# Graph-attention layernorm: packed input loads, uneven row groups, accumulator copies moved to ScalarE, and the last group's leaky term and epilogue moved to VectorE

A Trainium2 kernel in raw Bass, reviewed for correctness before it was run.

## The reference

~~~python
import numpy as np
import jax
import jax.numpy as jnp
def _softmax(x, axis=-1):
    return jax.nn.softmax(x, axis=axis)
def _gelu(x):
    return jax.nn.gelu(x, approximate=True)
def _silu(x):
    return jax.nn.silu(x)
def _sigmoid(x):
    return jax.nn.sigmoid(x)
def _layernorm(x, axis=-1, eps=1e-05):
    m = jnp.mean(x, axis=axis, keepdims=True)
    v = jnp.var(x, axis=axis, keepdims=True)
    return (x - m) / jnp.sqrt(v + eps)
def _scatter_add(tgt, idx, src, axis=0):
    return tgt.at[idx].add(src)
def _segment_sum(src, seg, n):
    return jax.ops.segment_sum(src, seg, n)
kernel_name = 'mk_adj_resnorm_d1_adj_r2_fb9445'
def setup_inputs(seed: int=0):
    np.random.seed(seed)
    _w = jnp.asarray
    def _rec_inputs():
        import jax
        import jax.numpy as jnp
        _gk = jax.random.key(seed)
        x = -9.806e-05 + 1 * jax.random.normal(jax.random.fold_in(_gk, 1), (4096, 64), jnp.float32)
        _w = (1.0 + jnp.arange(4096, dtype=jnp.float32)) ** (-0.5)
        _w = _w / _w.mean()
        _pij = jnp.clip(0.000488281 * _w[:, None] * _w[None, :], 0.0, 1.0)
        _a = jax.random.uniform(jax.random.fold_in(_gk, 2), (4096, 4096)) < _pij
        adj = _a.astype(jnp.int32)
        return (x, adj)
    x, adj = _rec_inputs()
    def _L0_gnn_setup():
        import jax, jax.numpy as jnp
        import numpy as np
        ALPHA = 0.2
        NEG_BIG = -9000000000000000.0
        key = jax.random.key(seed)
        k1, k2, k3, k4, k5 = jax.random.split(key, 5)
        N, M, F_in, F_out = (4096, 4096, 64, 64)
        item_embs = jax.random.normal(k1, (N, F_in), dtype=jnp.float32)
        entity_embs = jax.random.normal(k2, (M, F_in), dtype=jnp.float32)
        adj = jax.random.randint(k3, (N, M), 0, 2, dtype=jnp.int32)
        W = jax.random.normal(k4, (F_in, F_out), dtype=jnp.float32)
        a = jax.random.normal(k5, (2 * F_out, 1), dtype=jnp.float32)
        return {'item_embs': item_embs, 'entity_embs': entity_embs, 'adj': adj, 'W': W, 'a': a}
    _L0_gnn_all = _L0_gnn_setup()
    _L0_gnn_in = {k: v for k, v in _L0_gnn_all.items() if k in ('entity_embs', 'W', 'a')}
    del _L0_gnn_all
    return {'x': x, 'adj': adj, 'L0_gnn_entity_embs': _L0_gnn_in['entity_embs'], 'L0_gnn_W': _L0_gnn_in['W'], 'L0_gnn_a': _L0_gnn_in['a']}
def reference(x, adj, L0_gnn_entity_embs, L0_gnn_W, L0_gnn_a):
    import jax
    import jax.numpy as jnp
    def _L0_gnn_ref(item_embs, entity_embs, adj, W, a):
        import jax, jax.numpy as jnp
        import numpy as np
        ALPHA = 0.2
        NEG_BIG = -9000000000000000.0
        F_out = W.shape[1]
        Wh = item_embs @ W
        We = entity_embs @ W
        a1 = a[:F_out, 0]
        a2 = a[F_out:, 0]
        scores = (Wh @ a1)[:, None] + (We @ a2)[None, :]
        e = jnp.where(scores > 0, scores, ALPHA * scores)
        e = jnp.where(adj > 0, e, NEG_BIG)
        attention = jax.nn.softmax(e, axis=1)
        entity_emb_weighted = attention @ entity_embs
        h_prime = entity_emb_weighted + item_embs
        return jax.nn.elu(h_prime)
    x = _layernorm(x + _L0_gnn_ref(x, L0_gnn_entity_embs, adj, L0_gnn_W, L0_gnn_a), axis=-1)
    return x
_drawn_inputs = setup_inputs
def setup_inputs(seed=0):
    import zlib
    import numpy as np
    out = dict(_drawn_inputs(seed))
    spreads = {}
    factors = {}
    for name, (base, spread) in spreads.items():
        noise = np.random.default_rng([zlib.crc32(name.encode()), seed]).standard_normal(out[name].shape)
        drawn = base * np.exp(spread * noise) if base else spread * noise
        out[name] = jnp.asarray(drawn.astype(out[name].dtype))
    for name, factor in factors.items():
        out[name] = (out[name] * factor).astype(out[name].dtype)
    return out
~~~

## The kernel before

This version passed the check below.

~~~python
import numpy as np
import concourse.bass as bass
from concourse import mybir
from contextlib import ExitStack
P = 128
N, M, F = 4096, 4096, 64
SIZES = (4, 8, 8, 8, 4)
T = max(SIZES)
NG = len(SIZES)
TILE0 = [sum(SIZES[:g]) for g in range(NG)]
NT = N // P
NB = M // P
H = M // 2
HB = NB // 2
HALVES = [(g, f, t) for g in range(NG) for f in range(2) for t in range(SIZES[g])]
RING = 28
AHEAD = 4
SLOTS = 4
PARTS = 6
SUM_BLOCKS = 7
LAG = 4
FA = F + 1
ALPHA = 0.2
BIG = 8192.0
EPS = 1e-5
def attention_layernorm(nc, x, adj, ent, xT, entT, wT, aT, out):
    fp32, bf16, i32 = mybir.dt.float32, mybir.dt.bfloat16, mybir.dt.int32
    ALU, ACT, AX = mybir.AluOpType, mybir.ActivationFunctionType, mybir.AxisListType
    def rows(a, g):
        part = a[P * TILE0[g]:P * (TILE0[g] + SIZES[g]), :]
        return part.rearrange("(p t) m -> p t m", p=P)
    ctx = ExitStack()
    with ctx:
        def sb(name, shape, dt):
            return ctx.enter_context(nc.sbuf_tensor(name, shape, dt))
        def sem(name):
            return ctx.enter_context(nc.semaphore(name))
        mask = sb("mask", [P, RING, H], bf16)
        qn = sb("qn", [P, M], bf16)
        found = sb("found", [P, H], bf16)
        pb = sb("pb", [P, N], fp32)
        ent_sb = sb("ent_sb", [P, NB, FA], fp32)
        x_sb = sb("x_sb", [P, T, F], fp32)
        leaky = sb("leaky", [P, SLOTS, P * T], fp32)
        wts = sb("wts", [P, SLOTS, P * T], fp32)
        diag = sb("diag", [P, 2, T, P], bf16)
        ident = sb("ident", [P, P], bf16)
        wT_sb = sb("wT_sb", [F, 2, F], fp32)
        aT_sb = sb("aT_sb", [F, 2], fp32)
        a_rep = sb("a_rep", [F, 2, P], fp32)
        wa_rep = sb("wa_rep", [P, 2, P], fp32)
        wa2_row = sb("wa2_row", [P, F], fp32)
        onesf = sb("onesf", [P, P], fp32)
        identf = sb("identf", [P, P], fp32)
        acc_sb = sb("acc_sb", [FA, P * T], fp32)
        qcol = sb("qcol", [P, NB], fp32)
        q_hi = sb("q_hi", [P, NB], fp32)
        q_lo = sb("q_lo", [P, NB], fp32)
        pcol = sb("pcol", [P, NT], fp32)
        qm = sb("qm", [P, 2], fp32)
        qg = sb("qg", [P, 2], fp32)
        margin = sb("margin", [P, 1], fp32)
        qabs = sb("qabs", [P, 1], fp32)
        qrange = sb("qrange", [P, 1], fp32)
        qmin_neg = sb("qmin_neg", [P, 1], fp32)
        qmin = sb("qmin", [P, 1], fp32)
        qinv = sb("qinv", [P, 1], fp32)
        qoff = sb("qoff", [P, 1], fp32)
        top = sb("top", [P, 2, NT], fp32)
        empty = sb("empty", [P, NT], fp32)
        st = sb("st", [P, 4, T], fp32)
        ent_sum = sb("ent_sum", [P, FA], fp32)
        h = sb("h", [P, T, FA], fp32)
        e = sb("e", [P, T, F], fp32)
        y = sb("y", [P, T, F], fp32)
        rinv = sb("rinv", [P, T], fp32)
        mean = sb("mean", [P, T], fp32)
        var = sb("var", [P, T], fp32)
        rstd = sb("rstd", [P, T], fp32)
        mhalf = sb("mhalf", [P, T], fp32)
        y_out = sb("y_out", [P, T, F], fp32)
        ent_wa2 = wts[:, 0:2, :].rearrange("p s (b f) -> p (s b) f", f=F)
        turned = mask[:, RING - 4:RING, :].rearrange("p t m -> p (t m)").bitcast(fp32)
        X = [ctx.enter_context(nc.psum_tensor(f"X{i}", [P, P * T], fp32)) for i in range(3)]
        acc = [ctx.enter_context(nc.psum_tensor(f"acc{i}", [P, 512], fp32)) for i in range(2)]
        bank = [X[i][:, 512 * k:512 * k + 512] for i in range(3) for k in range(2)] + [a[:, :] for a in acc]
        w_in = sem("w_in")
        turned_in = sem("turned_in")
        ent_in = sem("ent_in")
        adj_in = [sem(f"adj_in{i}") for i in range(AHEAD)]
        x_in = sem("x_in")
        out_done = sem("out_done")
        ident_done = sem("ident_done")
        const_done = sem("const_done")
        wa_zero = sem("wa_zero")
        wa_mm = sem("wa_mm")
        wa_done = sem("wa_done")
        rep_done = sem("rep_done")
        qcol_step = sem("qcol_step")
        qmax_done = sem("qmax_done")
        q_all = sem("q_all")
        q_step = sem("q_step")
        q_parts = sem("q_parts")
        scale_done = sem("scale_done")
        q_mm = sem("q_mm")
        p_mm = sem("p_mm")
        q_lo_rows = sem("q_lo_rows")
        q_hi_rows = sem("q_hi_rows")
        p_rows = sem("p_rows")
        pcol_mm = sem("pcol_mm")
        pcol_done = sem("pcol_done")
        sum_mm = sem("sum_mm")
        sum_done = sem("sum_done")
        top_done = sem("top_done")
        mask_done = sem("mask_done")
        st_step = sem("st_step")
        diag_done = sem("diag_done")
        x_done = sem("x_done")
        leaky_done = sem("leaky_done")
        z_done = sem("z_done")
        w_done = sem("w_done")
        w_used = sem("w_used")
        acc_free = sem("acc_free")
        sums_done = sem("sums_done")
        sums_free = sem("sums_free")
        ep_step = sem("ep_step")
        rinv_done = sem("rinv_done")
        att_done = sem("att_done")
        elu_step = sem("elu_step")
        elu_done = sem("elu_done")
        y_done = sem("y_done")
        block = ctx.enter_context(nc.Block())
        SUMS = LAG + 3
        passes = []
        for g in range(NG):
            passes += [(g, b) for b in range(SUMS)] + [(g - 1, None)] * (g > 0) + [(g, b) for b in range(SUMS, NB)]
        passes.append((NG - 1, None))
        place = {at: n for n, at in enumerate(passes)}
        def slot(g, b):
            return X[place[g, b] % len(X)]
        def searched(g, b):
            return 0 if g + 1 == NG else -(-(b + 1) * 2 * SIZES[g + 1] // NB)
        qneg = top[:, 0, 0:NB]
        def sums_at(t):
            return slice(512 * (t // 4) + FA * (t % 4), 512 * (t // 4) + FA * (t % 4) + FA)
        def cols(g):
            return P * SIZES[g]
        def blocks_before(n):
            g, f, _ = HALVES[n]
            return NB * g + HB * (f + 1)
        def halves_before(g):
            return 2 * TILE0[g]
        @block.sync
        def _(sp):
            sp.dma_start(wT_sb[:, 0, :], wT).then_inc(w_in, 16)
            sp.dma_start(wT_sb[:, 1, :], wT).then_inc(w_in, 16)
            sp.dma_start(aT_sb[:, :], aT).then_inc(w_in, 16)
            sp.dma_start(turned[0:F], entT).then_inc(turned_in, 16)
            sp.dma_start(turned[F:2 * F], xT).then_inc(turned_in, 16)
            sp.dma_start(x_sb[:, 0:SIZES[0], :], rows(x, 0)).then_inc(x_in, 16)
            for g in range(NG):
                sp.wait_ge(y_done, g + 1)
                sp.dma_start(rows(out, g), y_out[:, 0:SIZES[g], :]).then_inc(out_done, 16)
                if g + 1 < NG:
                    sp.dma_start(x_sb[:, 0:SIZES[g + 1], :], rows(x, g + 1)).then_inc(x_in, 16)
            sp.wait_ge(out_done, 16 * NG)
        @block.gpsimd
        def _(pool):
            pool.memset(ident[:, :], 0.0).then_inc(ident_done, 1)
            pool.memset(identf[:, :], 0.0).then_inc(ident_done, 1)
            pool.wait_ge(ident_done, 2)
            pool.affine_select(out=identf[:, :], in_=identf[:, :], compare_op=ALU.not_equal, fill=1.0,
                               base=0, pattern=[[-1, P]], channel_multiplier=1).then_inc(ident_done, 1)
            pool.affine_select(out=ident[:, :], in_=ident[:, :], compare_op=ALU.not_equal, fill=1.0,
                               base=0, pattern=[[-1, P]], channel_multiplier=1).then_inc(ident_done, 1)
            def load(n):
                g, f, t = HALVES[n]
                if n == RING - 4:
                    pool.wait_ge(pcol_mm, 2)
                if n >= RING and (n == RING or blocks_before(n - RING) != blocks_before(n - RING - 1)):
                    pool.wait_ge(x_done, blocks_before(n - RING))
                if n >= AHEAD:
                    pool.wait_ge(mask_done, n - AHEAD + 1)
                pool.dma_start(mask[:, n % RING, :], rows(adj, g)[:, t, H * f:H * f + H]).then_inc(adj_in[n % AHEAD], 16)
            chained = [0]
            def chain(ins):
                chained[0] += 1
                ins.then_inc(ep_step, 1)
                pool.wait_ge(ep_step, chained[0])
            def add_up(total, src, n):
                width = F // 2
                while width:
                    to = e[:, 0:n, 0:width] if width > 1 else total[:, 0:n].unsqueeze(2)
                    chain(pool.tensor_tensor(to, src[:, 0:n, 0:width], src[:, 0:n, width:2 * width], ALU.add))
                    src, width = e, width // 2
            def finish(g, part):
                n = SIZES[g]
                y_g, e_g, x_gr = y[:, 0:n, :], e[:, 0:n, :], x_sb[:, 0:n, :]
                small = lambda a: a[:, 0:n]
                spread = lambda a: a[:, 0:n].unsqueeze(2).to_broadcast([P, n, F])
                if part == 0:
                    pool.wait_ge(rinv_done, g + 1)
                    pool.wait_ge(x_in, 16 * (g + 1))
                    chain(pool.tensor_tensor(y_g, h[:, 0:n, 0:F], spread(rinv), ALU.mult))
                    pool.tensor_tensor(y_g, y_g, x_gr, ALU.add).then_inc(att_done, 1)
                elif part == 1:
                    pool.wait_ge(elu_done, g + 1)
                    chain(pool.tensor_tensor(y_g, y_g, e_g, ALU.add))
                    chain(pool.tensor_tensor(y_g, y_g, x_gr, ALU.add))
                elif part == 2:
                    add_up(mean, y, n)
                    chain(pool.tensor_scalar(small(mean), small(mean), 1.0 / F, 0.0, ALU.mult, ALU.add))
                elif part == 3:
                    chain(pool.tensor_tensor(y_g, y_g, spread(mean), ALU.subtract))
                    chain(pool.tensor_tensor(e_g, y_g, y_g, ALU.mult))
                elif part == 4:
                    add_up(var, e, n)
                    chain(pool.tensor_scalar(small(var), small(var), 1.0 / F, EPS, ALU.mult, ALU.add))
                    chain(pool.tensor_tensor(small(rstd), small(var), small(mhalf), ALU.pow))
                else:
                    if g >= 1:
                        pool.wait_ge(out_done, 16 * g)
                    pool.tensor_tensor(y_out[:, 0:n, :], y_g, spread(rstd), ALU.mult).then_inc(y_done, 1)
            pool.wait_ge(w_in, 48)
            pool.wait_ge(ent_in, 16)
            for n in range(AHEAD):
                load(n)
            pool.wait_ge(qmax_done, 2)
            pool.partition_all_reduce(qg[:, :], qm[:, :], P, bass.bass_isa.ReduceOp.max).then_inc(q_all, 1)
            parts = []
            for g in range(NG):
                first = halves_before(g + 2) + searched(g + 1, SUMS) - 1 + AHEAD if g + 2 < NG else len(HALVES)
                parts += [(first + (part and part + 1), g, part) for part in range(PARTS)]
            for n in range(AHEAD, len(HALVES)):
                load(n)
                while parts[0][0] == n:
                    finish(*parts.pop(0)[1:])
            for _, g, part in parts:
                finish(g, part)
        @block.scalar
        def _(act):
            act.dma_start(ent_sb[:, :, 0:F], ent.rearrange("(b p) f -> p b f", p=P)).then_inc(ent_in, 16)
            act.wait_ge(const_done, 2)
            act.activation(rstd[:, :], mhalf[:, :], ACT.Exp)
            act.wait_ge(scale_done, 1)
            for c in range(4, 8):
                act.wait_ge(q_mm, c + 1)
                act.activation(qn[:, 512 * c:512 * c + 512], bank[c], ACT.Identity, bias=qoff[:, :],
                               scale=qinv[:, :]).then_inc(q_hi_rows, 1)
            for c in range(8):
                act.wait_ge(p_mm, c + 1)
                act.activation(pb[:, 512 * c:512 * c + 512], bank[c], ACT.Copy).then_inc(p_rows, 1)
            act.wait_ge(p_rows, 8)
            act.wait_ge(q_parts, 1)
            def weights(g, b, c):
                part = wts[:, c, 0:cols(g)]
                act.wait_ge(z_done, NB * g + b + 1)
                act.activation(part, part, ACT.Exp, bias=q_lo[:, bass.ds(b, 1)]).then_inc(w_done, 1)
            def relus(g, b, c):
                act.activation(leaky[:, c, 0:cols(g)], pb[:, P * TILE0[g]:P * TILE0[g] + cols(g)], ACT.Relu,
                               bias=q_hi[:, bass.ds(b, 1)], scale=1 - ALPHA).then_inc(leaky_done, 1)
            def elu(g):
                y_g, e_g = y[:, 0:SIZES[g], :], e[:, 0:SIZES[g], :]
                act.wait_ge(att_done, g + 1)
                act.activation(e_g, y_g, ACT.Relu, scale=-1.0).then_inc(elu_step, 1)
                act.wait_ge(elu_step, 2 * g + 1)
                act.activation(e_g, e_g, ACT.Exp, scale=-1.0).then_inc(elu_step, 1)
                act.activation(y_g, y_g, ACT.Relu)
                act.wait_ge(elu_step, 2 * g + 2)
                act.activation(e_g, e_g, ACT.Copy, bias=-1.0).then_inc(elu_done, 1)
            def turns(g, first, last):
                with act.Fori(first, last) as v:
                    for c in range(SLOTS):
                        weights(g, SLOTS * v + c - SLOTS, c)
                        relus(g, SLOTS * v + c, c)
            for g in range(NG):
                for c in range(SLOTS):
                    if g:
                        weights(g - 1, NB - SLOTS + c, c)
                    relus(g, c, c)
                turns(g, 1, 3)
                if g:
                    elu(g - 1)
                turns(g, 3, NB // SLOTS)
            for c in range(SLOTS):
                weights(NG - 1, NB - SLOTS + c, c)
            elu(NG - 1)
        @block.vector
        def _(dve):
            def clamp(n):
                part = mask[:, n % RING, :]
                dve.wait_ge(adj_in[n % AHEAD], 16 * (n // AHEAD + 1))
                dve.tensor_scalar(part, part, 1.0, 0.0, ALU.min, ALU.max).then_inc(mask_done, 1)
            dve.memset(onesf[:, :], 1.0).then_inc(const_done, 1)
            dve.memset(mhalf[:, :], -0.5).then_inc(const_done, 1)
            dve.memset(wa_rep[:, :, :], 0.0).then_inc(wa_zero, 1)
            dve.memset(ent_sb[:, :, F:FA], 1.0).then_inc(const_done, 1)
            dve.wait_ge(const_done, 1)
            dve.wait_ge(w_in, 48)
            dve.tensor_tensor(a_rep[:, :, :], onesf[0:F, :].unsqueeze(1).to_broadcast([F, 2, P]),
                              aT_sb[:, :].unsqueeze(2).to_broadcast([F, 2, P]), ALU.mult).then_inc(rep_done, 1)
            dve.wait_ge(wa_mm, 1)
            dve.wait_ge(wa_zero, 1)
            dve.tensor_copy(wa_rep[0:F, 0, :], bank[0][0:F, P:2 * P]).then_inc(wa_done, 1)
            dve.tensor_copy(wa_rep[F:2 * F, 1, :], bank[0][F:2 * F, 0:P]).then_inc(wa_done, 1)
            dve.tensor_copy(wa2_row[:, :], bank[0][:, 2 * P:2 * P + F]).then_inc(wa_done, 1)
            dve.wait_ge(wa_done, 3)
            dve.wait_ge(ent_in, 16)
            dve.tensor_tensor(ent_wa2[:, :, :], ent_sb[:, :, 0:F], wa2_row[:, :].unsqueeze(1).to_broadcast([P, NB, F]),
                              ALU.mult).then_inc(qcol_step, 1)
            dve.wait_ge(qcol_step, 1)
            dve.tensor_reduce(qcol[:, :], ent_wa2[:, :, :], AX.X, ALU.add).then_inc(qcol_step, 1)
            dve.wait_ge(qcol_step, 2)
            dve.tensor_reduce(qm[:, 0:1], qcol[:, :], AX.X, ALU.max).then_inc(qmax_done, 1)
            dve.tensor_scalar(qneg, qcol[:, :], -1.0, None, ALU.mult).then_inc(q_step, 1)
            dve.wait_ge(q_step, 1)
            dve.tensor_reduce(qm[:, 1:2], qneg, AX.X, ALU.max).then_inc(qmax_done, 1)
            dve.tensor_scalar(q_hi[:, :], qcol[:, :], 1 - ALPHA, None, ALU.mult)
            dve.tensor_scalar(q_lo[:, :], qcol[:, :], ALPHA, None, ALU.mult).then_inc(q_parts, 1)
            dve.wait_ge(q_all, 1)
            dve.tensor_tensor(qabs[:, :], qg[:, 0:1], qg[:, 1:2], ALU.max)
            dve.tensor_tensor(qrange[:, :], qg[:, 0:1], qg[:, 1:2], ALU.add).then_inc(q_step, 1)
            dve.wait_ge(q_step, 2)
            dve.tensor_scalar(margin[:, :], qrange[:, :], 0.01, 1e-6, ALU.mult, ALU.add).then_inc(q_step, 1)
            dve.wait_ge(q_step, 3)
            dve.scalar_tensor_tensor(margin[:, :], qabs[:, :], 1e-4, margin[:, :], ALU.mult, ALU.add).then_inc(q_step, 1)
            dve.wait_ge(q_step, 4)
            dve.tensor_tensor(qmin_neg[:, :], qg[:, 1:2], margin[:, :], ALU.add)
            dve.scalar_tensor_tensor(qrange[:, :], margin[:, :], 2.0, qrange[:, :], ALU.mult, ALU.add).then_inc(q_step, 1)
            dve.wait_ge(q_step, 5)
            dve.reciprocal(qinv[:, :], qrange[:, :]).then_inc(q_step, 1)
            dve.tensor_scalar(qmin[:, :], qmin_neg[:, :], -1.0, None, ALU.mult)
            dve.wait_ge(q_step, 6)
            dve.tensor_tensor(qoff[:, :], qmin_neg[:, :], qinv[:, :], ALU.mult).then_inc(scale_done, 1)
            clamp(0)
            for i in range(2):
                dve.wait_ge(q_mm, 2 * i + 2)
                dve.tensor_scalar(qn[:, 1024 * i:1024 * i + 1024], X[i][:, :], qmin_neg[:, :], qinv[:, :], ALU.add,
                                  ALU.mult).then_inc(q_lo_rows, 1)
            dve.wait_ge(q_lo_rows, 2)
            def search(n):
                if n + 1 < len(HALVES):
                    clamp(n + 1)
                g, f, t = HALVES[n]
                dve.wait_ge(mask_done, n + 1)
                if n:
                    dve.wait_ge(top_done, n)
                dve.tensor_tensor_reduce(out=found[:, :], in0=mask[:, n % RING, :], in1=qn[:, H * f:H * f + H],
                                         scale=1.0, scalar=0.0, op0=ALU.mult, op1=ALU.max,
                                         accum_out=top[:, f, TILE0[g] + t:TILE0[g] + t + 1]).then_inc(top_done, 1)
            def make_diag(g):
                m = SIZES[g]
                s = slice(TILE0[g], TILE0[g] + m)
                n = 6 * g
                dve.wait_ge(top_done, halves_before(g) + 2 * m)
                dve.tensor_tensor(st[:, 3, 0:m], top[:, 0, s], top[:, 1, s], ALU.max).then_inc(st_step, 1)
                dve.wait_ge(st_step, n + 1)
                dve.tensor_scalar(empty[:, s], st[:, 3, 0:m], 0.0, None, ALU.is_le)
                dve.tensor_scalar(st[:, 0, 0:m], st[:, 3, 0:m], qrange[:, :], qmin[:, :], ALU.mult, ALU.add).then_inc(st_step, 1)
                dve.wait_ge(st_step, n + 2)
                dve.tensor_tensor(st[:, 1, 0:m], st[:, 0, 0:m], pcol[:, s], ALU.add).then_inc(st_step, 1)
                dve.wait_ge(st_step, n + 3)
                dve.tensor_scalar(st[:, 2, 0:m], st[:, 1, 0:m], 0.0, 1 - ALPHA, ALU.max, ALU.mult).then_inc(st_step, 1)
                dve.wait_ge(st_step, n + 4)
                dve.scalar_tensor_tensor(st[:, 2, 0:m], st[:, 0, 0:m], ALPHA, st[:, 2, 0:m], ALU.mult, ALU.add).then_inc(st_step, 1)
                dve.wait_ge(st_step, n + 5)
                dve.tensor_scalar(st[:, 3, 0:m], st[:, 2, 0:m], -1.0, BIG, ALU.mult, ALU.add).then_inc(st_step, 1)
                dve.wait_ge(st_step, n + 6)
                dve.tensor_tensor(diag[:, g % 2, 0:m], ident[:, :].unsqueeze(1).to_broadcast([P, m, P]),
                                  st[:, 3, 0:m].unsqueeze(2).to_broadcast([P, m, P]), ALU.mult).then_inc(diag_done, 1)
            def exponents(g, b):
                i, n = NB * g + b, cols(g)
                if i >= SLOTS:
                    dve.wait_ge(w_used, i - SLOTS + 1)
                dve.wait_ge(x_done, i + 1)
                dve.wait_ge(leaky_done, i + 1)
                dve.scalar_tensor_tensor(wts[:, i % SLOTS, 0:n], slot(g, b)[:, 0:n], -BIG, leaky[:, i % SLOTS, 0:n],
                                         ALU.add, ALU.add).then_inc(z_done, 1)
            def take_acc(g):
                dve.wait_ge(w_used, NB * g + NB)
                if g:
                    dve.wait_ge(sums_done, g)
                for a in range(cols(g) // 512):
                    ins = dve.tensor_copy(acc_sb[:, 512 * a:512 * a + 512], acc[a][0:FA, :])
                ins.then_inc(acc_free, 1)
            def take_sums(g):
                dve.wait_ge(sums_done, g + 1)
                if g:
                    dve.wait_ge(y_done, g)
                for t in range(SIZES[g]):
                    r = TILE0[g] + t
                    ins = dve.scalar_tensor_tensor(h[:, t, :], ent_sum[:, :], empty[:, r:r + 1],
                                                   slot(g, None)[:, sums_at(t)], ALU.mult, ALU.add)
                ins.then_inc(sums_free, 1)
                dve.wait_ge(sums_free, g + 1)
                dve.reciprocal(rinv[:, 0:SIZES[g]], h[:, 0:SIZES[g], F]).then_inc(rinv_done, 1)
            def supertile(g):
                for b in range(NB):
                    for n in range(searched(g, b - 1), searched(g, b)):
                        search(halves_before(g + 1) + n)
                        if n == 2 * SIZES[g + 1] - 1:
                            make_diag(g + 1)
                    if g and b == LAG:
                        take_acc(g - 1)
                    if g and b == SUMS:
                        take_sums(g - 1)
                    exponents(g, b)
            for n in range(2 * SIZES[0]):
                if n == SIZES[0]:
                    dve.wait_ge(q_hi_rows, 4)
                search(n)
            dve.wait_ge(pcol_mm, 1)
            dve.tensor_copy(pcol[:, 0:SIZES[0]], acc[0][:, 512 - NT:512 - NT + SIZES[0]]).then_inc(pcol_done, 1)
            dve.wait_ge(pcol_done, 1)
            make_diag(0)
            dve.wait_ge(pcol_mm, 2)
            dve.tensor_copy(pcol[:, SIZES[0]:NT], acc[1][:, 512 - NT + SIZES[0]:512]).then_inc(pcol_done, 1)
            dve.wait_ge(sum_mm, 1)
            dve.tensor_reduce(ent_sum[:, :], acc[1][:, 0:FA * SUM_BLOCKS].rearrange("p (b f) -> p f b", f=FA),
                              AX.X, ALU.add).then_inc(sum_done, 1)
            for g in range(NG):
                supertile(g)
            take_acc(NG - 1)
            take_sums(NG - 1)
        @block.tensor
        def _(pe):
            pe.wait_ge(w_in, 48)
            pe.wait_ge(rep_done, 1)
            pe.matmul(bank[0][:, 0:2 * P], wT_sb[:, :, :].rearrange("g k f -> g (k f)"), a_rep[:, :, :].rearrange("f k m -> f (k m)"), start=True, stop=True)
            pe.matmul(bank[0][:, 2 * P:2 * P + F], a_rep[:, 1, :], wT_sb[:, 0, :], start=True, stop=True).then_inc(wa_mm, 1)
            pe.wait_ge(wa_done, 3)
            pe.wait_ge(turned_in, 32)
            for c in range(8):
                pe.matmul(bank[c], wa_rep[:, 0, :], turned[:, 512 * c:512 * c + 512], start=True, stop=True).then_inc(q_mm, 1)
            for c in range(8):
                if c < 4:
                    pe.wait_ge(q_lo_rows, c // 2 + 1)
                else:
                    pe.wait_ge(q_hi_rows, c - 3)
                pe.matmul(bank[c], wa_rep[:, 1, :], turned[:, 512 * c:512 * c + 512], start=True, stop=True).then_inc(p_mm, 1)
            def p_cols(a, first, last):
                for t in range(first, last):
                    ins = pe.matmul(acc[a][:, 512 - NT + t:512 - NT + t + 1], turned[:, P * t:P * t + P], wa_rep[:, 1, 0:1], start=True, stop=True)
                ins.then_inc(pcol_mm, 1)
            pe.wait_ge(p_rows, 7)
            p_cols(0, 0, SIZES[0])
            pe.wait_ge(p_rows, 8)
            pe.wait_ge(ent_in, 16)
            pe.wait_ge(const_done, 3)
            for b in range(0, NB, SUM_BLOCKS):
                k = min(SUM_BLOCKS, NB - b)
                ins = pe.matmul(acc[1][:, 0:FA * k], onesf[:, :], ent_sb[:, b:b + k, :].rearrange("p b f -> p (b f)"),
                                start=(b == 0), stop=(b + k >= NB))
            ins.then_inc(sum_mm, 1)
            p_cols(1, SIZES[0], NT)
            pe.wait_ge(pcol_done, 1)
            pe.wait_ge(ident_done, 4)
            def slot_free(g, b):
                n = place[g, b] - len(X)
                if n >= 0:
                    before, block = passes[n]
                    if block is None:
                        pe.wait_ge(sums_free, before + 1)
                    else:
                        pe.wait_ge(z_done, NB * before + block + 1)
            def turn(g, b):
                first = halves_before(g) + SIZES[g] * (b // HB)
                slot_free(g, b)
                for t in range(SIZES[g]):
                    ins = pe.matmul(slot(g, b)[:, P * t:P * t + P],
                                    mask[:, (first + t) % RING, P * (b % HB):P * (b % HB) + P],
                                    diag[:, g % 2, t, :], start=True, stop=True)
                ins.then_inc(x_done, 1)
            def weigh(g, b):
                i = NB * g + b
                pe.wait_ge(w_done, i + 1)
                if g and b == 0:
                    pe.wait_ge(acc_free, g)
                for a in range(cols(g) // 512):
                    ins = pe.matmul(acc[a][0:FA, :], ent_sb[:, b, :], wts[:, i % SLOTS, 512 * a:512 * a + 512],
                                    start=(b == 0), stop=(b == NB - 1))
                ins.then_inc(w_used, 1)
            def turn_back(g):
                pe.wait_ge(acc_free, g + 1)
                slot_free(g, None)
                for t in range(SIZES[g]):
                    ins = pe.transpose(slot(g, None)[:, sums_at(t)],
                                       acc_sb[:, P * t:P * t + P], identf[0:FA, 0:FA])
                ins.then_inc(sums_done, 1)
            for g in range(NG):
                pe.wait_ge(diag_done, g + 1)
                for b in range(NB):
                    turn(g, b)
                    if g and b == SUMS - 1:
                        turn_back(g - 1)
                    if b >= LAG:
                        weigh(g, b - LAG)
                    elif g:
                        weigh(g - 1, NB + b - LAG)
            for b in range(NB - LAG, NB):
                weigh(NG - 1, b)
            turn_back(NG - 1)
def kernel(x, adj, L0_gnn_entity_embs, L0_gnn_W, L0_gnn_a):
    import concourse.bacc as bacc
    from concourse.bass_utils import run_bass_kernel_spmd
    x, adj, ent = np.asarray(x), np.asarray(adj), np.asarray(L0_gnn_entity_embs)
    w, a = np.asarray(L0_gnn_W), np.asarray(L0_gnn_a)
    parts = [x[P * a:P * (a + n)].reshape(P, n, F).transpose(2, 1, 0).reshape(F, P * n) for a, n in zip(TILE0, SIZES)]
    xT = np.concatenate(parts, axis=1)
    arrays = {"x": x, "adj": adj, "ent": ent, "xT": xT, "entT": ent.T, "wT": w.T, "aT": a.reshape(2, F).T}
    arrays = {k: np.ascontiguousarray(v) for k, v in arrays.items()}
    nc = bacc.Bacc("TRN2", target_bir_lowering=False, num_devices=1)
    args = {k: nc.dram_tensor(f"{k}_dram", v.shape, mybir.dt.from_np(v.dtype), kind="ExternalInput").ap()
            for k, v in arrays.items()}
    out = nc.dram_tensor("out_dram", (N, F), mybir.dt.float32, kind="ExternalOutput").ap()
    attention_layernorm(nc, **args, out=out)
    r = run_bass_kernel_spmd(nc, [{f"{k}_dram": v for k, v in arrays.items()}], core_ids=[0])
    return r.results[0]["out_dram"]
~~~

## The change

The version shortens the start and the tail of the kernel. Host-side packing turns the small weight loads into one DMA, and the transposed operands arrive in two column halves so that the first projections can begin before the second half lands. Row groups become (4, 8, 8, 7, 5), and ScalarE copies the PSUM accumulators instead of VectorE. For the last group VectorE computes the leaky term and most of the epilogue, and the factor 1 - ALPHA is folded into `pb` once.

~~~diff
--- before.py
+++ after.py
@@ -3,9 +3,9 @@
 from concourse import mybir
 from contextlib import ExitStack
 P = 128
 N, M, F = 4096, 4096, 64
-SIZES = (4, 8, 8, 8, 4)
+SIZES = (4, 8, 8, 7, 5)
 T = max(SIZES)
 NG = len(SIZES)
 TILE0 = [sum(SIZES[:g]) for g in range(NG)]
 NT = N // P
@@ -22,9 +22,9 @@
 FA = F + 1
 ALPHA = 0.2
 BIG = 8192.0
 EPS = 1e-5
-def attention_layernorm(nc, x, adj, ent, xT, entT, wT, aT, out):
+def attention_layernorm(nc, x, adj, ent_blocks, turned_in, weights_in, out):
     fp32, bf16, i32 = mybir.dt.float32, mybir.dt.bfloat16, mybir.dt.int32
     ALU, ACT, AX = mybir.AluOpType, mybir.ActivationFunctionType, mybir.AxisListType
     def rows(a, g):
         part = a[P * TILE0[g]:P * (TILE0[g] + SIZES[g]), :]
@@ -44,10 +44,9 @@
         leaky = sb("leaky", [P, SLOTS, P * T], fp32)
         wts = sb("wts", [P, SLOTS, P * T], fp32)
         diag = sb("diag", [P, 2, T, P], bf16)
         ident = sb("ident", [P, P], bf16)
-        wT_sb = sb("wT_sb", [F, 2, F], fp32)
-        aT_sb = sb("aT_sb", [F, 2], fp32)
+        w_sb = sb("w_sb", [F, 2 * F + 2], fp32)
         a_rep = sb("a_rep", [F, 2, P], fp32)
         wa_rep = sb("wa_rep", [P, 2, P], fp32)
         wa2_row = sb("wa2_row", [P, F], fp32)
         onesf = sb("onesf", [P, P], fp32)
@@ -84,9 +83,9 @@
         X = [ctx.enter_context(nc.psum_tensor(f"X{i}", [P, P * T], fp32)) for i in range(3)]
         acc = [ctx.enter_context(nc.psum_tensor(f"acc{i}", [P, 512], fp32)) for i in range(2)]
         bank = [X[i][:, 512 * k:512 * k + 512] for i in range(3) for k in range(2)] + [a[:, :] for a in acc]
         w_in = sem("w_in")
-        turned_in = sem("turned_in")
+        cols_in = sem("cols_in")
         ent_in = sem("ent_in")
         adj_in = [sem(f"adj_in{i}") for i in range(AHEAD)]
         x_in = sem("x_in")
         out_done = sem("out_done")
@@ -116,8 +115,9 @@
         st_step = sem("st_step")
         diag_done = sem("diag_done")
         x_done = sem("x_done")
         leaky_done = sem("leaky_done")
+        leaky_last_done = sem("leaky_last_done")
         z_done = sem("z_done")
         w_done = sem("w_done")
         w_used = sem("w_used")
         acc_free = sem("acc_free")
@@ -128,8 +128,13 @@
         att_done = sem("att_done")
         elu_step = sem("elu_step")
         elu_done = sem("elu_done")
         y_done = sem("y_done")
+        last_step = sem("last_step")
+        last_att_done = sem("last_att_done")
+        last_var_done = sem("last_var_done")
+        last_rstd_done = sem("last_rstd_done")
+        last_done = sem("last_done")
         block = ctx.enter_context(nc.Block())
         SUMS = LAG + 3
         passes = []
         for g in range(NG):
@@ -144,23 +149,27 @@
         def sums_at(t):
             return slice(512 * (t // 4) + FA * (t % 4), 512 * (t // 4) + FA * (t % 4) + FA)
         def cols(g):
             return P * SIZES[g]
+        def acc_parts(g):
+            return [(a, min(512, cols(g) - 512 * a)) for a in range(-(-cols(g) // 512))]
         def blocks_before(n):
             g, f, _ = HALVES[n]
             return NB * g + HB * (f + 1)
         def halves_before(g):
             return 2 * TILE0[g]
         @block.sync
         def _(sp):
-            sp.dma_start(wT_sb[:, 0, :], wT).then_inc(w_in, 16)
-            sp.dma_start(wT_sb[:, 1, :], wT).then_inc(w_in, 16)
-            sp.dma_start(aT_sb[:, :], aT).then_inc(w_in, 16)
-            sp.dma_start(turned[0:F], entT).then_inc(turned_in, 16)
-            sp.dma_start(turned[F:2 * F], xT).then_inc(turned_in, 16)
+            sp.dma_start(w_sb[:, :], weights_in).then_inc(w_in, 16)
+            sp.dma_start(ent_sb[:, :, 0:F], ent_blocks).then_inc(ent_in, 16)
+            for k in range(2):
+                sp.dma_start(turned[:, H * k:H * k + H], turned_in[:, H * k:H * k + H]).then_inc(cols_in, 16)
             sp.dma_start(x_sb[:, 0:SIZES[0], :], rows(x, 0)).then_inc(x_in, 16)
             for g in range(NG):
-                sp.wait_ge(y_done, g + 1)
+                if g < NG - 1:
+                    sp.wait_ge(y_done, g + 1)
+                else:
+                    sp.wait_ge(last_done, 1)
                 sp.dma_start(rows(out, g), y_out[:, 0:SIZES[g], :]).then_inc(out_done, 16)
                 if g + 1 < NG:
                     sp.dma_start(x_sb[:, 0:SIZES[g + 1], :], rows(x, g + 1)).then_inc(x_in, 16)
             sp.wait_ge(out_done, 16 * NG)
@@ -220,27 +229,29 @@
                 else:
                     if g >= 1:
                         pool.wait_ge(out_done, 16 * g)
                     pool.tensor_tensor(y_out[:, 0:n, :], y_g, spread(rstd), ALU.mult).then_inc(y_done, 1)
-            pool.wait_ge(w_in, 48)
+            pool.wait_ge(w_in, 16)
             pool.wait_ge(ent_in, 16)
             for n in range(AHEAD):
                 load(n)
             pool.wait_ge(qmax_done, 2)
             pool.partition_all_reduce(qg[:, :], qm[:, :], P, bass.bass_isa.ReduceOp.max).then_inc(q_all, 1)
             parts = []
-            for g in range(NG):
+            for g in range(NG - 1):
                 first = halves_before(g + 2) + searched(g + 1, SUMS) - 1 + AHEAD if g + 2 < NG else len(HALVES)
                 parts += [(first + (part and part + 1), g, part) for part in range(PARTS)]
             for n in range(AHEAD, len(HALVES)):
                 load(n)
                 while parts[0][0] == n:
                     finish(*parts.pop(0)[1:])
             for _, g, part in parts:
                 finish(g, part)
+            n = SIZES[NG - 1]
+            pool.wait_ge(last_var_done, 1)
+            pool.tensor_tensor(rstd[:, 0:n], var[:, 0:n], mhalf[:, 0:n], ALU.pow).then_inc(last_rstd_done, 1)
         @block.scalar
         def _(act):
-            act.dma_start(ent_sb[:, :, 0:F], ent.rearrange("(b p) f -> p b f", p=P)).then_inc(ent_in, 16)
             act.wait_ge(const_done, 2)
             act.activation(rstd[:, :], mhalf[:, :], ACT.Exp)
             act.wait_ge(scale_done, 1)
             for c in range(4, 8):
@@ -248,43 +259,60 @@
                 act.activation(qn[:, 512 * c:512 * c + 512], bank[c], ACT.Identity, bias=qoff[:, :],
                                scale=qinv[:, :]).then_inc(q_hi_rows, 1)
             for c in range(8):
                 act.wait_ge(p_mm, c + 1)
-                act.activation(pb[:, 512 * c:512 * c + 512], bank[c], ACT.Copy).then_inc(p_rows, 1)
+                act.activation(pb[:, 512 * c:512 * c + 512], bank[c], ACT.Copy,
+                               scale=1 - ALPHA).then_inc(p_rows, 1)
             act.wait_ge(p_rows, 8)
             act.wait_ge(q_parts, 1)
             def weights(g, b, c):
                 part = wts[:, c, 0:cols(g)]
                 act.wait_ge(z_done, NB * g + b + 1)
                 act.activation(part, part, ACT.Exp, bias=q_lo[:, bass.ds(b, 1)]).then_inc(w_done, 1)
             def relus(g, b, c):
                 act.activation(leaky[:, c, 0:cols(g)], pb[:, P * TILE0[g]:P * TILE0[g] + cols(g)], ACT.Relu,
-                               bias=q_hi[:, bass.ds(b, 1)], scale=1 - ALPHA).then_inc(leaky_done, 1)
+                               bias=q_hi[:, bass.ds(b, 1)]).then_inc(leaky_done, 1)
             def elu(g):
                 y_g, e_g = y[:, 0:SIZES[g], :], e[:, 0:SIZES[g], :]
-                act.wait_ge(att_done, g + 1)
+                if g < NG - 1:
+                    act.wait_ge(att_done, g + 1)
+                else:
+                    act.wait_ge(last_att_done, 1)
                 act.activation(e_g, y_g, ACT.Relu, scale=-1.0).then_inc(elu_step, 1)
                 act.wait_ge(elu_step, 2 * g + 1)
                 act.activation(e_g, e_g, ACT.Exp, scale=-1.0).then_inc(elu_step, 1)
                 act.activation(y_g, y_g, ACT.Relu)
                 act.wait_ge(elu_step, 2 * g + 2)
                 act.activation(e_g, e_g, ACT.Copy, bias=-1.0).then_inc(elu_done, 1)
+            def take_acc(g):
+                act.wait_ge(w_used, NB * g + NB)
+                if g:
+                    act.wait_ge(sums_done, g)
+                for a, n in acc_parts(g):
+                    ins = act.activation(acc_sb[:, 512 * a:512 * a + n], acc[a][0:FA, 0:n], ACT.Copy)
+                ins.then_inc(acc_free, 1)
             def turns(g, first, last):
                 with act.Fori(first, last) as v:
                     for c in range(SLOTS):
                         weights(g, SLOTS * v + c - SLOTS, c)
-                        relus(g, SLOTS * v + c, c)
+                        if g < NG - 1:
+                            relus(g, SLOTS * v + c, c)
             for g in range(NG):
+                by_act = g < NG - 1
                 for c in range(SLOTS):
                     if g:
                         weights(g - 1, NB - SLOTS + c, c)
-                    relus(g, c, c)
+                    if by_act:
+                        relus(g, c, c)
+                if g:
+                    take_acc(g - 1)
                 turns(g, 1, 3)
                 if g:
                     elu(g - 1)
                 turns(g, 3, NB // SLOTS)
             for c in range(SLOTS):
                 weights(NG - 1, NB - SLOTS + c, c)
+            take_acc(NG - 1)
             elu(NG - 1)
         @block.vector
         def _(dve):
             def clamp(n):
@@ -295,11 +323,11 @@
             dve.memset(mhalf[:, :], -0.5).then_inc(const_done, 1)
             dve.memset(wa_rep[:, :, :], 0.0).then_inc(wa_zero, 1)
             dve.memset(ent_sb[:, :, F:FA], 1.0).then_inc(const_done, 1)
             dve.wait_ge(const_done, 1)
-            dve.wait_ge(w_in, 48)
+            dve.wait_ge(w_in, 16)
             dve.tensor_tensor(a_rep[:, :, :], onesf[0:F, :].unsqueeze(1).to_broadcast([F, 2, P]),
-                              aT_sb[:, :].unsqueeze(2).to_broadcast([F, 2, P]), ALU.mult).then_inc(rep_done, 1)
+                              w_sb[:, 2 * F:2 * F + 2].unsqueeze(2).to_broadcast([F, 2, P]), ALU.mult).then_inc(rep_done, 1)
             dve.wait_ge(wa_mm, 1)
             dve.wait_ge(wa_zero, 1)
             dve.tensor_copy(wa_rep[0:F, 0, :], bank[0][0:F, P:2 * P]).then_inc(wa_done, 1)
             dve.tensor_copy(wa_rep[F:2 * F, 1, :], bank[0][F:2 * F, 0:P]).then_inc(wa_done, 1)
@@ -367,23 +395,23 @@
                 dve.tensor_scalar(st[:, 3, 0:m], st[:, 2, 0:m], -1.0, BIG, ALU.mult, ALU.add).then_inc(st_step, 1)
                 dve.wait_ge(st_step, n + 6)
                 dve.tensor_tensor(diag[:, g % 2, 0:m], ident[:, :].unsqueeze(1).to_broadcast([P, m, P]),
                                   st[:, 3, 0:m].unsqueeze(2).to_broadcast([P, m, P]), ALU.mult).then_inc(diag_done, 1)
+            def leaky_last(b):
+                g = NG - 1
+                dve.tensor_scalar(leaky[:, b % SLOTS, 0:cols(g)], pb[:, P * TILE0[g]:P * TILE0[g] + cols(g)],
+                                  q_hi[:, b:b + 1], 0.0, ALU.add, ALU.max).then_inc(leaky_last_done, 1)
             def exponents(g, b):
                 i, n = NB * g + b, cols(g)
                 if i >= SLOTS:
                     dve.wait_ge(w_used, i - SLOTS + 1)
                 dve.wait_ge(x_done, i + 1)
-                dve.wait_ge(leaky_done, i + 1)
+                if g < NG - 1:
+                    dve.wait_ge(leaky_done, i + 1)
+                else:
+                    dve.wait_ge(leaky_last_done, b + 1)
                 dve.scalar_tensor_tensor(wts[:, i % SLOTS, 0:n], slot(g, b)[:, 0:n], -BIG, leaky[:, i % SLOTS, 0:n],
                                          ALU.add, ALU.add).then_inc(z_done, 1)
-            def take_acc(g):
-                dve.wait_ge(w_used, NB * g + NB)
-                if g:
-                    dve.wait_ge(sums_done, g)
-                for a in range(cols(g) // 512):
-                    ins = dve.tensor_copy(acc_sb[:, 512 * a:512 * a + 512], acc[a][0:FA, :])
-                ins.then_inc(acc_free, 1)
             def take_sums(g):
                 dve.wait_ge(sums_done, g + 1)
                 if g:
                     dve.wait_ge(y_done, g)
@@ -393,18 +421,44 @@
                                                    slot(g, None)[:, sums_at(t)], ALU.mult, ALU.add)
                 ins.then_inc(sums_free, 1)
                 dve.wait_ge(sums_free, g + 1)
                 dve.reciprocal(rinv[:, 0:SIZES[g]], h[:, 0:SIZES[g], F]).then_inc(rinv_done, 1)
+            def finish_last():
+                g, n = NG - 1, SIZES[NG - 1]
+                y_g, e_g, x_gr = y[:, 0:n, :], e[:, 0:n, :], x_sb[:, 0:n, :]
+                spread = lambda a: a[:, 0:n].unsqueeze(2).to_broadcast([P, n, F])
+                chained = [0]
+                def chain(ins):
+                    chained[0] += 1
+                    ins.then_inc(last_step, 1)
+                    dve.wait_ge(last_step, chained[0])
+                dve.wait_ge(rinv_done, g + 1)
+                dve.wait_ge(x_in, 16 * (g + 1))
+                chain(dve.tensor_tensor(y_g, h[:, 0:n, 0:F], spread(rinv), ALU.mult))
+                dve.tensor_tensor(y_g, y_g, x_gr, ALU.add).then_inc(last_att_done, 1)
+                dve.wait_ge(elu_done, g + 1)
+                chain(dve.tensor_tensor(y_g, y_g, e_g, ALU.add))
+                chain(dve.tensor_tensor(y_g, y_g, x_gr, ALU.add))
+                chain(dve.tensor_reduce(mean[:, 0:n], y_g, AX.X, ALU.add))
+                chain(dve.scalar_tensor_tensor(y_g, spread(mean), -1.0 / F, y_g, ALU.mult, ALU.add))
+                chain(dve.tensor_tensor(e_g, y_g, y_g, ALU.mult))
+                chain(dve.tensor_reduce(var[:, 0:n], e_g, AX.X, ALU.add))
+                dve.tensor_scalar(var[:, 0:n], var[:, 0:n], 1.0 / F, EPS, ALU.mult, ALU.add).then_inc(last_var_done, 1)
+                dve.wait_ge(last_rstd_done, 1)
+                dve.wait_ge(out_done, 16 * g)
+                dve.tensor_tensor(y_out[:, 0:n, :], y_g, spread(rstd), ALU.mult).then_inc(last_done, 1)
             def supertile(g):
+                if g == NG - 1:
+                    leaky_last(0)
                 for b in range(NB):
                     for n in range(searched(g, b - 1), searched(g, b)):
                         search(halves_before(g + 1) + n)
                         if n == 2 * SIZES[g + 1] - 1:
                             make_diag(g + 1)
-                    if g and b == LAG:
-                        take_acc(g - 1)
                     if g and b == SUMS:
                         take_sums(g - 1)
+                    if g == NG - 1 and b + 1 < NB:
+                        leaky_last(b + 1)
                     exponents(g, b)
             for n in range(2 * SIZES[0]):
                 if n == SIZES[0]:
                     dve.wait_ge(q_hi_rows, 4)
@@ -419,19 +473,20 @@
             dve.tensor_reduce(ent_sum[:, :], acc[1][:, 0:FA * SUM_BLOCKS].rearrange("p (b f) -> p f b", f=FA),
                               AX.X, ALU.add).then_inc(sum_done, 1)
             for g in range(NG):
                 supertile(g)
-            take_acc(NG - 1)
             take_sums(NG - 1)
+            finish_last()
         @block.tensor
         def _(pe):
-            pe.wait_ge(w_in, 48)
+            pe.wait_ge(w_in, 16)
             pe.wait_ge(rep_done, 1)
-            pe.matmul(bank[0][:, 0:2 * P], wT_sb[:, :, :].rearrange("g k f -> g (k f)"), a_rep[:, :, :].rearrange("f k m -> f (k m)"), start=True, stop=True)
-            pe.matmul(bank[0][:, 2 * P:2 * P + F], a_rep[:, 1, :], wT_sb[:, 0, :], start=True, stop=True).then_inc(wa_mm, 1)
+            pe.matmul(bank[0][:, 0:2 * P], w_sb[:, 0:2 * F], a_rep[:, :, :].rearrange("f k m -> f (k m)"), start=True, stop=True)
+            pe.matmul(bank[0][:, 2 * P:2 * P + F], a_rep[:, 1, :], w_sb[:, 0:F], start=True, stop=True).then_inc(wa_mm, 1)
             pe.wait_ge(wa_done, 3)
-            pe.wait_ge(turned_in, 32)
             for c in range(8):
+                if c % 4 == 0:
+                    pe.wait_ge(cols_in, 16 * (c // 4 + 1))
                 pe.matmul(bank[c], wa_rep[:, 0, :], turned[:, 512 * c:512 * c + 512], start=True, stop=True).then_inc(q_mm, 1)
             for c in range(8):
                 if c < 4:
                     pe.wait_ge(q_lo_rows, c // 2 + 1)
@@ -475,10 +530,10 @@
                 i = NB * g + b
                 pe.wait_ge(w_done, i + 1)
                 if g and b == 0:
                     pe.wait_ge(acc_free, g)
-                for a in range(cols(g) // 512):
-                    ins = pe.matmul(acc[a][0:FA, :], ent_sb[:, b, :], wts[:, i % SLOTS, 512 * a:512 * a + 512],
+                for a, n in acc_parts(g):
+                    ins = pe.matmul(acc[a][0:FA, 0:n], ent_sb[:, b, :], wts[:, i % SLOTS, 512 * a:512 * a + n],
                                     start=(b == 0), stop=(b == NB - 1))
                 ins.then_inc(w_used, 1)
             def turn_back(g):
                 pe.wait_ge(acc_free, g + 1)
@@ -506,9 +561,12 @@
     x, adj, ent = np.asarray(x), np.asarray(adj), np.asarray(L0_gnn_entity_embs)
     w, a = np.asarray(L0_gnn_W), np.asarray(L0_gnn_a)
     parts = [x[P * a:P * (a + n)].reshape(P, n, F).transpose(2, 1, 0).reshape(F, P * n) for a, n in zip(TILE0, SIZES)]
     xT = np.concatenate(parts, axis=1)
-    arrays = {"x": x, "adj": adj, "ent": ent, "xT": xT, "entT": ent.T, "wT": w.T, "aT": a.reshape(2, F).T}
+    ent_blocks = ent.reshape(NB, P, F).transpose(1, 0, 2)
+    turned_in = np.concatenate([ent.T, xT], axis=0)
+    weights_in = np.concatenate([w.T, w.T, a.reshape(2, F).T], axis=1)
+    arrays = {"x": x, "adj": adj, "ent_blocks": ent_blocks, "turned_in": turned_in, "weights_in": weights_in}
     arrays = {k: np.ascontiguousarray(v) for k, v in arrays.items()}
     nc = bacc.Bacc("TRN2", target_bir_lowering=False, num_devices=1)
     args = {k: nc.dram_tensor(f"{k}_dram", v.shape, mybir.dt.from_np(v.dtype), kind="ExternalInput").ap()
             for k, v in arrays.items()}
~~~

## The check

The check is the build for the chip, then a run in the instruction-level simulator with its race detector on. The run must end, and the outputs must be finite and agree with the reference within bounds. The ways it can end:

A. it passes
B. a data race: two accesses to the same memory (SBUF, PSUM or DRAM) that nothing orders, a PSUM bank conflict among them
C. a semaphore race: a wait that different increments can meet, or an increment or clear that is not ordered with a wait and can change what the wait sees
D. deadlock or hang: instructions wait on each other for ever, whether the build finds the cycle, the simulator stops, or the run times out
E. NaN or inf turns up in an output or on the way
F. wrong values: finite, but they differ from the reference by more than the check allows
G. a read of memory that was never written or still holds another tile's data, or an access out of bounds
H. the build refuses the kernel: no space, an operand or instruction that the hardware rules do not allow, or a check of the builder such as low-precision accumulation
I. the chip stops the program with an error

## The review, before the run

**Input loads.** `w_in` has one DMA, and all three waiters ask for 16. The packed `weights_in` is 64 x 130 and matches `w_sb`; columns 0:128 are w.T twice and 128:130 are the two halves of a. `ent_in` has one DMA, and `ent_blocks` has the layout of the old rearrange. `turned_in` stacks ent.T on xT, and `xT` follows the new SIZES.

**`cols_in`, the doubtful place.** SP issues two DMAs back to back, both with `.then_inc(cols_in, 16)`, and nothing waits between them. PE then runs `pe.wait_ge(cols_in, 16 * (c // 4 + 1))`. It waits for 16 before reading `turned[:, 0:2048]` and for 32 before the rest.

At the first wait both DMAs may be in flight, so 32 increments are pending. The value 16 can come from the first DMA, from the second, or from a mixture such as 9 + 7. The Trainium skill (DMA: Bandwidth & Descriptors) says that completion is not FIFO per issuing engine. It also says that two in-flight DMAs sharing a semaphore can pass the lower threshold before the first has landed.

The previous version waited for the total, 32, which only both DMAs could supply. Other shared DMA semaphores are safe:
- `adj_in` has one semaphore per in-flight slot, and `load(n)` waits on `mask_done`.
- `x_in` and `out_done` have one DMA outstanding at a time, ordered through `y_done` (the last `out_done` DMA through `last_done`).

Only `cols_in` breaks the pattern.

**Accumulator copy on ScalarE.** `take_acc(g-1)` waits for `w_used` = 32g. PE reaches that after turn(g,3), which needs z_done of (g,0). For g < 4 that needs relus(g,0), which ACT issues earlier, and for g = 4 `leaky_last(0)`, which VectorE issues earlier, so there is no cycle. `weigh(g,0)` waits on `acc_free`, and `acc_sb` reuse waits on `sums_done`. The prologue's DVE reads of acc[1] are still ordered before weigh(1,0) through z_done and w_done.

**Sizes.** `acc_parts` gives 512+384 for group 3 and 512+128 for group 4, the same in the matmul and the copy. `sums_at` stays inside a bank for 7 and 5 tiles.

**Pool schedule.** Epilogue parts start at n = 31, 47 and 60, and group 3's start at 64. The list never empties inside the load loop. Group 2 starts after load 60, which needs clamp 56; DVE does that in search 55, before take_sums(2) at block 7. No deadlock was found.

**`leaky` in the last group.** `leaky_last(b+1)` precedes `exponents(4,b)`. The read-after-write is covered by `leaky_last_done >= b+1`. In steady state, slot reuse is covered because exponents(4,b-1) waits for leaky_last(b-1), which was issued after exponents(4,b-3).

At the boundary, slot 0 was last read by exponents(3,28), which is known complete through turn(3,31). Slot 1 was last read by exponents(3,29), and no wait covers it before leaky_last(1). Only VectorE's in-order execution protects that write-after-read. It is a second, smaller risk.

`pb` reaches VectorE through `leaky_done`. `leaky_done` stops at 128, and only groups 0–3 wait on it.

**Last epilogue.** Chained operations wait on `last_step`. y, h, mean, var and rstd are free because take_sums(4) waits for y_done 4. The x load waits for the same y_done, and `x_in` 80 is reached. `y_out` is protected by `out_done` 64. The handoffs to ACT and Pool use single-producer semaphores. `y_done` ends at 4, and SP waits on `last_done` for group 4.

**Numerics.** relu(0.8p + 0.8q) is unchanged up to rounding. `pb` has no reader that needs it unscaled; the row maximum uses `pcol`. Mean and variance use 1/F consistently.

**Build.** SBUF use is nearly unchanged. Copy with an immediate scale, and tensor_scalar with one pointer and one immediate, look legal.

The least trusted line is the partial wait on `cols_in`. It runs early, so it would be reported before anything later.

A 0.21, B 0.12, C 0.58, D 0.03, E 0.01, F 0.02, G 0.01, H 0.02, I 0.00
Forecast: C

## The result

The version failed with a semaphore race.

~~~text
SemaphoreRace: PE (I-2422) waits for semaphore $101 cols_in >= 16, which can be met by SP (I-54) (incremented it to 16) and also by SP (I-55) (incremented it to 32): on hardware the wait may pass after either.
~~~

## The repair

A later version passed the same check. Against the failing version:

~~~diff
--- before.py
+++ after.py
@@ -84,7 +84,7 @@
         acc = [ctx.enter_context(nc.psum_tensor(f"acc{i}", [P, 512], fp32)) for i in range(2)]
         bank = [X[i][:, 512 * k:512 * k + 512] for i in range(3) for k in range(2)] + [a[:, :] for a in acc]
         w_in = sem("w_in")
-        cols_in = sem("cols_in")
+        cols_in = [sem(f"cols_in{k}") for k in range(2)]
         ent_in = sem("ent_in")
         adj_in = [sem(f"adj_in{i}") for i in range(AHEAD)]
         x_in = sem("x_in")
@@ -162,7 +162,7 @@
             sp.dma_start(w_sb[:, :], weights_in).then_inc(w_in, 16)
             sp.dma_start(ent_sb[:, :, 0:F], ent_blocks).then_inc(ent_in, 16)
             for k in range(2):
-                sp.dma_start(turned[:, H * k:H * k + H], turned_in[:, H * k:H * k + H]).then_inc(cols_in, 16)
+                sp.dma_start(turned[:, H * k:H * k + H], turned_in[:, H * k:H * k + H]).then_inc(cols_in[k], 16)
             sp.dma_start(x_sb[:, 0:SIZES[0], :], rows(x, 0)).then_inc(x_in, 16)
             for g in range(NG):
                 if g < NG - 1:
@@ -398,6 +398,7 @@
                                   st[:, 3, 0:m].unsqueeze(2).to_broadcast([P, m, P]), ALU.mult).then_inc(diag_done, 1)
             def leaky_last(b):
                 g = NG - 1
+                dve.wait_ge(z_done, NB * g + b - SLOTS + 1)
                 dve.tensor_scalar(leaky[:, b % SLOTS, 0:cols(g)], pb[:, P * TILE0[g]:P * TILE0[g] + cols(g)],
                                   q_hi[:, b:b + 1], 0.0, ALU.add, ALU.max).then_inc(leaky_last_done, 1)
             def exponents(g, b):
@@ -485,7 +486,7 @@
             pe.wait_ge(wa_done, 3)
             for c in range(8):
                 if c % 4 == 0:
-                    pe.wait_ge(cols_in, 16 * (c // 4 + 1))
+                    pe.wait_ge(cols_in[c // 4], 16)
                 pe.matmul(bank[c], wa_rep[:, 0, :], turned[:, 512 * c:512 * c + 512], start=True, stop=True).then_inc(q_mm, 1)
             for c in range(8):
                 if c < 4:
~~~

## Which parts matter

Each of these was run through the same check:

- only the part of the repair at lines 401 to 401 (from `dve.tensor_scalar(leaky[:, b % SLOTS, 0:cols(g)], pb[:, P * TILE0[g]:P`) of the failing version: failed with a semaphore race, as before
- the repair without its part at lines 401 to 401 (from `dve.tensor_scalar(leaky[:, b % SLOTS, 0:cols(g)], pb[:, P * TILE0[g]:P`) of the failing version: failed with a data race ("RaceCondition: Single-core race (core 0) / WRITE(leaky) without proper synchronization with prior op READ(leaky) which is DVE instruction #410, but this WRITE is only synchronized with DVE instructions through #409. / Prior Instruction I-2203 : DVE TensorScalarPtr wait:S[leaky_done]>=126 out=[dt.float32@wts_set+1024:[[4096, 128], [1, 896]]] in=[dt.float32@X2_set:[[1024, 128], [1, 896]], -8192, dt.float32@leaky_set+1024:[[4096, 128], [1, 896]]] op0=AluOpType.add reverse0=False op1=AluOpType.add reverse1=False apply_transpose=False is_tensor_scalar_addr=Fa")

## Why

The fault lies in one semaphore shared by two DMAs and a wait for only part of their total. SP runs a loop of two trips, `for k in range(2):`, and each trip issues a copy into one half of `turned` ending in `.then_inc(cols_in, 16)`. SP has no wait between them. They are the only instructions that increment `cols_in`, so I-54, which raises it to 16, is the trip k = 0, and I-55, which raises it to 32, is k = 1.

PE waits with `pe.wait_ge(cols_in, 16 * (c // 4 + 1))` at c = 0 and c = 4, so for 16 and then 32. The wait for 32 needs both copies complete and is sound. The wait for 16 is meant to say that columns 0:2048 have landed. Both copies may be in flight, so 16 can also come from the second copy, or from part of each. The message says the first of these: `cols_in >= 16` "can be met by SP (I-54) ... and also by SP (I-55)". The matmuls for c = 0 to 3 then read `turned[:, 512 * c:512 * c + 512]` without proof that those bytes are there. The version before waited once for the full 32 (`pe.wait_ge(turned_in, 32)`). Splitting that wait by column half, on the same single semaphore, created the fault.

The repair makes `cols_in` a list of two. Copy k increments `cols_in[k]`, and PE waits with `pe.wait_ge(cols_in[c // 4], 16)`. Each semaphore now has one producer, and 16 is its whole count. This is a cure, since each wait names the copy whose bytes are read next. A single wait for `cols_in` at 32 before the loop should also be sound, at the cost of the overlap; not run.

The repair's other line, `dve.wait_ge(z_done, NB * g + b - SLOTS + 1)`, has nothing to do with this message. With that line alone, the check failed with a semaphore race as before. It removes a second, independent fault. With the semaphore lines but without it, the check failed with a data race on `leaky`.

That race can be placed by counting:
- The prior reader waits for `leaky_done` >= 126, so i = 125 = 32 * 3 + 29: it is `exponents(3, 29)`. Slot 125 % 4 = 1 matches the offset of 1024.
- The next write of slot 1 is `leaky_last(1)`. In the last group `searched` gives no searches, so VectorE's order is `exponents(3, 31)`, `leaky_last(0)`, `leaky_last(1)`, `exponents(4, 0)`.
- The furthest VectorE completion known by then comes through `x_done` >= 128 in `exponents(3, 31)`. `turn(3, 31)` waited for the X slot used three passes earlier, that of block 28, so for `z_done` >= 125. That is `exponents(3, 28)`, the instruction just before `exponents(3, 29)`. It fits "only synchronized with DVE instructions through #409".
- For b = 1 the added wait is 128 + 1 - 4 + 1 = 126, which is exactly `exponents(3, 29)`.

So both parts of the repair are needed, and the semaphore race is reported first. The other changed areas (packed weights, uneven groups, the accumulator copy on ScalarE, VectorE's epilogue) are left as they were by the repair and passed with it. The runs do not show how often the early wait would pass on hardware, or what error would follow.

## On a chip

Yes, the `cols_in` wait can do harm on a chip: the Trainium skill (DMA: Bandwidth & Descriptors) says completion is not ordered per issuing engine, and that two in-flight DMAs on one semaphore can pass the lower threshold before the first has landed, with stale partitions observed on trn2. Here PE could multiply stale parts of `turned` into q and give wrong results with no error. For the second fault, the rewrite of `leaky` on the same engine, nothing shown establishes harm on a chip.

## The review in hindsight

The review was right. The deciding step was to put the two increments beside the two thresholds: 32 increments may be pending at the first wait, so "The value 16 can come from the first DMA, from the second, or from a mixture such as 9 + 7." It then compared this with the earlier version's single wait for the total, and with `adj_in`, `x_in` and `out_done`, and found only `cols_in` breaking the pattern.

It also found the second fault at the right place: slot 1, last read by `exponents(3,29)`, with "no wait covers it before leaky_last(1)". The run without that part of the repair confirms reader and slot. Calling it "a second, smaller risk" understated it for this check, which rejects the kernel on that ground once `cols_in` is repaired. VectorE's program order alone was not accepted as an ordering there.

## What to carry to other kernels

When one DMA is split into pieces so that a consumer can start early, give each piece its own semaphore and wait for that semaphore's full count, or wait for the total. A partial threshold on a semaphore shared by DMAs in flight does not say which one landed. When work moves to another engine, recount who last read each ring slot at the boundary between the old and the new producer: steady-state waits may not cover the first trips. Here a write after a read on the same engine still needed a wait to pass this check.
